# Batched quadratic-kernel attention with layer norm, followed by gated expert routing

A Trainium2 kernel in raw Bass, and a series of changes to it. Each change is traced through the code, then its result is given.

The first phase loops over 8 batches. In each, `pe` projects queries, keys and values and forms scores and weighted sums for 16 heads, while `act`, `dve` and `pool` square, mask and split the weights. Four heads form a group: `copy_sums` puts their numerators into `att` and their denominators, 32 rows per head, into one plane of `denoms`, `dve` inverts the plane, `act` spreads the inverses over `inverse` and over the plane itself, and `pool` multiplies `att` in `divide`. `pe` then projects `att`, the rows are normalised and stored, and router logits are kept for a second phase that gathers rows, runs the experts and scatters the results. All engines run their own queues, and counted semaphores such as `copied`, `inverted`, `spread`, `moved` and `divided` are what orders them.

## The inputs

The reference program's inputs, by name, type and shape:

~~~text
L0_attn_x: float32 [8, 512, 256]
L0_attn_Wq: float32 [256, 256]
L0_attn_Wk: float32 [256, 256]
L0_attn_Wv: float32 [1024, 256]
L0_attn_Wk_enc: float32 [256, 256]
L0_attn_Wv_enc: float32 [1024, 256]
L0_attn_Wout: float32 [256, 1024]
L0_ffn_w1: float32 [8, 256, 1024]
L0_ffn_b1: float32 [8, 1024]
L0_ffn_w2: float32 [8, 1024, 256]
L0_ffn_b2: float32 [8, 256]
L0_ffn_wr: float32 [256, 8]
L0_ffn_br: float32 [8]
~~~

## The kernel

This version passes the check below. Parts that the changes do not touch are left out, as marked.

~~~python
from contextlib import ExitStack
import numpy as np
import concourse.bass as bass
from concourse import mybir
F32 = mybir.dt.float32
F32R = mybir.dt.float32r
BF16 = mybir.dt.bfloat16
I32 = mybir.dt.int32
ALU = mybir.AluOpType
ACT = mybir.ActivationFunctionType
AX = mybir.AxisListType
P = 128
B, N, D = 8, 512, 256
H, FD, HD = 16, 16, 64
NT = N // P
KD = D // P
PAIRS = H // 2
PM = 4
NK = N + P
E, I = 8, 1024
TOK = B * N
TT = TOK // P
IC = I // P
SLOTS = TT + E - 1
CQ = float(1.0 / (4.0 * np.sqrt(2.0)))
HALF_ROOT = float(np.sqrt(0.5))
EPS_Z, EPS_LN = 1e-12, 1e-5
SKIP = 2 * TOK
BLOCKS = [(NT, 0, 0), (0, 0, 512), (1, 128, 1024), (3, 384, 1408), (2, 256, 1536)]
HALVES = [(0, 1024), (1024, 1792)]
XP = 8
ONES = 32
GROUPS = PAIRS // 2
ATT = 4
X_HEADS = (5, 6, 7, 7, 10, 11, 14, 15)
RING = 2
U_Q, U_K, U_KE, U_V, U_HEAD = 0, 1, 2, 3, 8
USES = U_HEAD + 2 * H
def attention_and_experts(nc, xT_in, x_in, wqk_in, wv_in, wo_in, w1_in, b1_in, w2_in, b2_in, wr_in, br_in, out):
    ybuf = nc.dram_tensor("attention_rows", [TOK + 1, D], F32).ap()
    with ExitStack() as ctx:
        def sem(name):
            return ctx.enter_context(nc.semaphore(name))
        logits = ctx.enter_context(nc.sbuf_tensor("logits", [P, TT, E], F32))
        ident = ctx.enter_context(nc.sbuf_tensor("ident", [P, P], F32))
        attention(nc, sem, xT_in, x_in, wqk_in, wv_in, wo_in, wr_in, br_in, ybuf, logits, ident)
        experts(nc, sem, w1_in, b1_in, w2_in, b2_in, ybuf, logits, ident, out)
def attention(nc, sem, xT_in, x_in, wqk_in, wv_in, wo_in, wr_in, br_in, ybuf, logits, ident):
    with ExitStack() as ctx:
        def sb(name, shape, dt=F32):
            return ctx.enter_context(nc.sbuf_tensor(name, shape, dt))
        def ps(name, shape):
            return ctx.enter_context(nc.psum_tensor(name, shape, F32))
        wqk_h, wqk_l = sb("wqk_h", [P, 3, KD, D], F32R), sb("wqk_l", [P, 3, KD, D], F32R)
        wv_h, wv_l = sb("wv_h", [P, 2, KD, I], F32R), sb("wv_l", [P, 2, KD, I], F32R)
        wo = sb("wo", [P, PAIRS, D])
        wr = sb("wr", [P, KD, E])
        br = sb("br", [P, E])
# ... lines 59 to 64 left out
        weights_h, weights_l = sb("weights_h", [P, 2, 1792], F32R), sb("weights_l", [P, 2, 1792], F32R)
        values_h = sb("values_h", [P, NT + 1, H, HD + ONES], F32R)
        values_l = sb("values_l", [P, NT + 1, H, HD], F32R)
        att = sb("att", [P, ATT, N])
        denoms = sb("denoms", [P, 2, N])
        inverse = sb("inverse", [P, N])
        y = sb("y", [P, NT, D])
        xT = y[:, :, :].rearrange("p t d -> p (t d)").rearrange("p (k n) -> p k n", k=KD)
# ... lines 73 to 77 left out
        rstd = sb("rstd", [P, NT])
        zrow = denoms[0:1, 0, 0:D]
        slot = [ps("slot0", [P, 1024]), ps("slot1", [P, 1024])]
        osum = [ps("osum0", [P, N]), ps("osum1", [P, N])]
# ... lines 82 to 87 left out
        masks = sem("masks")
        xT_loaded, xrow_loaded = sem("xT_loaded"), sem("xrow_loaded")
        x_split = sem("x_split")
        slot_full = sem("slot_full")
        slot_free = [sem("slot_free0"), sem("slot_free1")]
        qk_hi, qk_lo = sem("qk_hi"), sem("qk_lo")
        op_ready = [sem(f"op_ready{i}") for i in range(RING)]
        v_hi = sem("v_hi")
        squared, masked, parts = sem("squared"), sem("masked"), sem("parts")
        w_hi = [sem("w_hi0"), sem("w_hi1")]
        o_full, copied, divided, att_used = sem("o_full"), sem("copied"), sem("divided"), sem("att_used")
        inverted, spread = sem("inverted"), sem("spread")
        moved = sem("moved")
        y_step, rstd_step, y_ready = sem("y_step"), sem("rstd_step"), sem("y_ready")
        turned, yT_ready = sem("turned"), sem("yT_ready")
        logits_full, logits_read = sem("logits_full"), sem("logits_read")
        y_stored = sem("y_stored")
        pool_passed, dve_passed, sp_passed = sem("pool_passed"), sem("dve_passed"), sem("sp_passed")
        CHUNKS = [(0, 0), (0, 1), (0, 2), (1, 0), (1, 1), (1, 2), (1, 3)]
        STEPS = 1 + 2 * NT
        FREED = U_HEAD // 2
        def use(it, u):
            return it * USES + u
        def batches(eng, body):
            body(0, True, False)
            with eng.Fori(1, B - 1) as it:
                body(it, False, False)
            body(B - 1, False, True)
        block = ctx.enter_context(nc.Block())
        @block.sync
        def _(sp):
            sp.dma_start(xT[:, :, :], xT_in[0]).then_inc(xT_loaded, 16)
            for n, (kind, c) in enumerate(CHUNKS):
                if n >= 2:
                    sp.wait_ge(w_split, 2 * (n - 1))
                src = wqk_in[:, c, :] if kind == 0 else wv_in[:, c, :]
                sp.dma_start(raw[:, n % 2, 0:src.shape[1]], src).then_inc(w_loaded[n % 2], 16)
            sp.dma_start(wo[:, :, :], wo_in).then_inc(small_loaded, 16)
            sp.dma_start(wr[:, :, :], wr_in).then_inc(small_loaded, 16)
# ... lines 127 to 129 left out
            def body(it, first, last):
                sp.wait_ge(qk_hi, it * 3 + 3)
                sp.wait_ge(qk_lo, it * 3 + 3)
                for p in range(PAIRS):
                    m, r = p // PM, 32 * (p % PM)
                    if p >= RING:
                        sp.wait_ge(slot_full, use(it, U_HEAD + 4 * (p - RING) + 4))
                    elif not first:
                        sp.wait_ge(slot_full, use(it, U_HEAD + 4 * (p - RING + PAIRS) + 4) - USES)
                    for c in range(4):
                        sp.dma_start(kop[32 * c:32 * c + 32, p % RING, :].bitcast(F32),
                                     (kh, kl, kh, kl)[c][r:r + 32, m, :].bitcast(F32)).then_inc(op_ready[p % RING], 16)
                        for s in range(0, 32, FD):
                            sp.dma_start(qop[32 * c + s:32 * c + s + FD, p % RING, s // FD, :].bitcast(F32),
                                         (qh, ql, ql, qh)[c][r + s:r + s + FD, m, :].bitcast(F32))\
                                .then_inc(op_ready[p % RING], 16)
                    if p == 1 and not first:
                        store(it - 1)
                    if p == 2 and not last:
                        if not first:
                            sp.wait_ge(y_stored, it * 16)
                            sp.sem_inc(sp_passed, 1)
                            sp.wait_ge(turned, it)
                        sp.dma_start(xT[:, :, :], xT_in[it + 1]).then_inc(xT_loaded, 16)
                sp.wait_ge(parts, it * (2 * H) + 2 * H)
                sp.dma_start(xrow[:, :, :], x_in[it]).then_inc(xrow_loaded, 16)
            def store(it):
                sp.wait_ge(y_ready, it * NT + NT)
                sp.dma_start(ybuf[1:TOK + 1, :].rearrange("(b t p) d -> b p t d", p=P, t=NT)[it],
                             y[:, :, :]).then_inc(y_stored, 16)
            batches(sp, body)
            store(B - 1)
            sp.wait_ge(y_stored, 16 * B)
            sp.wait_ge(small_loaded, 64)
        @block.gpsimd
        def _(pool):
            pool.memset(zrow, 0.0).then_inc(zeroed, 1)
            pool.memset(qop[:, :, :, :].bitcast(F32), 0.0).then_inc(zeroed, 1)
            pool.memset(ident[:, :], 0.0).then_inc(masks, 1)
            pool.memset(values_h[:, :, :, HD:HD + ONES].bitcast(F32), 1.0).then_inc(consts, 1)
            pool.memset(eps[:, :], EPS_LN).then_inc(masks, 1)
            pool.memset(minus_half[:, :], -0.5).then_inc(masks, 1)
# ... lines 172 to 174 left out
            def split_x(b, n):
                if n == 0:
                    pool.wait_ge(xT_loaded, b * 16 + 16)
                    pool.sem_inc(pool_passed, 1)
                    if not (isinstance(b, int) and b == 0):
                        pool.wait_ge(slot_full, use(b, U_HEAD) - USES)
                        pool.sem_inc(pool_passed, 1)
                k, c = n * KD // XP, n % (XP // KD) * (KD * N // XP)
                cols = slice(c, c + KD * N // XP)
                pool.tensor_copy(xh[:, k, cols], xT[:, k, cols]).then_inc(x_split, 1)
                pool.wait_ge(x_split, b * (2 * XP) + (2 * n + 1))
                pool.tensor_tensor(xl[:, k, cols], xT[:, k, cols], xh[:, k, cols].bitcast(F32),
                                   ALU.subtract).then_inc(x_split, 1)
            for n in range(XP):
                split_x(0, n)
            def deviation(b):
                pool.wait_ge(y_step, b * STEPS + STEPS)
                pool.tensor_tensor(rstd[:, :], mv[:, :, 1], eps[:, :].to_broadcast([P, NT]),
                                   ALU.add).then_inc(rstd_step, 1)
                pool.wait_ge(rstd_step, b * 2 + 1)
                pool.tensor_tensor(rstd[:, :], rstd[:, :], minus_half[:, :].to_broadcast([P, NT]),
                                   ALU.pow).then_inc(rstd_step, 1)
            def body(it, first, last):
                def cut(k, a, blocks):
                    w = raw[:, k, a:a + blocks * P].rearrange("p (b c) -> p b c", b=blocks)
                    pool.affine_select(out=w, in_=w, compare_op=ALU.is_ge, fill=-0.5, base=0,
                                       pattern=[[0, blocks], [1, P]], channel_multiplier=-1).then_inc(masked, 1)
                def divide(p):
                    g = p // 2
                    if p % 2 == 0:
                        pool.wait_ge(spread, it * (3 * GROUPS) + (3 * g + 3))
                        by = inverse[:, :]
                    else:
                        by = denoms[:, g % 2, :]
                        pool.wait_ge(moved, it * (2 * GROUPS) + (2 * g + 2))
                    pool.tensor_tensor(att[:, p % ATT, :], att[:, p % ATT, :], by, ALU.mult).then_inc(divided, 1)
                if not first:
                    deviation(it - 1)
                for h in range(H):
                    pool.wait_ge(squared, it * (2 * H) + (2 * h + 1))
                    pool.sem_inc(pool_passed, 1)
                    cut(h % 2, 512, 1)
                    if h in (8, 12):
                        divide((h - 8) // 2)
                    pool.wait_ge(squared, it * (2 * H) + (2 * h + 2))
                    pool.sem_inc(pool_passed, 1)
                    cut(h % 2, 1024, 1)
                    cut(h % 2, 1408, 2)
                    if h in (9, 13):
                        divide((h - 7) // 2)
                    for n in range(XP):
                        if X_HEADS[n] == h and not last:
                            split_x(it + 1, n)
                divide(PAIRS - 4)
                divide(PAIRS - 3)
                divide(PAIRS - 2)
                divide(PAIRS - 1)
            batches(pool, body)
            deviation(B - 1)
        @block.scalar
        def _(act):
            def body(it, first, last):
                def square(h, half):
                        a, b = HALVES[half]
                        u = U_HEAD + 2 * h + half
                        act.wait_ge(slot_full, use(it, u) + 1)
                        if h >= 2 or not first:
                            act.wait_ge(parts, it * (2 * H) + (2 * h - 3 + half))
                        act.activation(raw[:, h % 2, a:b], slot[half][:, 0:b - a], ACT.Square,
                                       bias=HALF_ROOT).then_inc(squared, 1)
                def high_weights(h):
                    a, b = HALVES[1]
                    act.wait_ge(masked, it * (3 * H) + (3 * h + 3))
                    if h >= 2 or not first:
                        act.wait_ge(o_full, it * H + (h - 1))
                    act.activation(weights_h[:, h % 2, a:b], raw[:, h % 2, a:b], ACT.Identity,
                                   bias=0.5).then_inc(w_hi[1], 1)
                def copy_sums(h):
                    p, g, r = h // 2, h // 4, HD * (h % 2)
                    act.wait_ge(o_full, it * H + (h + 1))
                    if p >= ATT or not first:
                        act.wait_ge(att_used, it * PAIRS + (p - ATT + 1))
                    act.activation(att[r:r + HD, p % ATT, :], osum[h % 2][0:HD, :], ACT.Copy).then_inc(copied, 1)
                    if g >= 2 or not first:
                        act.wait_ge(divided, it * PAIRS + (2 * g - 2))
                    r += ONES * (p % 2)
                    act.activation(denoms[r:r + ONES, g % 2, :], osum[h % 2][HD:HD + ONES, :],
                                   ACT.Identity, bias=EPS_Z).then_inc(copied, 1)
                act.wait_ge(slot_full, use(it, U_Q) + 1)
                act.activation(qh[:, :, :], slot[0][:, :].rearrange("p (m n) -> p m n", m=2), ACT.Copy,
                               scale=CQ).then_inc(qk_hi, 1)
                act.wait_ge(slot_full, use(it, U_K) + 1)
                act.activation(kh[:, :, 0:N], slot[1][:, :].rearrange("p (m n) -> p m n", m=2),
                               ACT.Copy).then_inc(qk_hi, 1)
                act.wait_ge(slot_full, use(it, U_KE) + 1)
                act.activation(kh[:, :, N:NK], slot[0][:, 0:2 * P].rearrange("p (m n) -> p m n", m=2),
                               ACT.Copy).then_inc(qk_hi, 1)
                for t in range(NT + 1):
                    if t == 1 and not first:
                        spread_inverses(it - 1, GROUPS - 1)
                    act.wait_ge(slot_full, use(it, U_V + t) + 1)
                    if t == 0 and not first:
                        act.wait_ge(o_full, it * H)
                    act.activation(values_h[:, t, :, 0:HD],
                                   slot[(U_V + t) % 2][:, :].rearrange("p (h d) -> p h d", h=H),
                                   ACT.Copy).then_inc(v_hi, 1)
                for h in range(H):
                    if h >= 3:
                        copy_sums(h - 3)
                    square(h, 0)
                    if h >= 1:
                        high_weights(h - 1)
                    square(h, 1)
                    if h in (7, 11, 15):
                        spread_inverses(it, (h - 7) // 4)
                copy_sums(H - 3)
                high_weights(H - 1)
                copy_sums(H - 2)
                copy_sums(H - 1)
            def spread_inverses(b, g):
                act.wait_ge(inverted, b * GROUPS + (g + 1))
                if g > 0 or not (isinstance(b, int) and b == 0):
                    act.wait_ge(divided, b * PAIRS + (2 * g - 1))
                src = denoms[:, g % 2, :]
                act.activation(inverse[:, :], src, ACT.Copy).then_inc(spread, 1)
                act.wait_ge(spread, b * (3 * GROUPS) + (3 * g + 1))
                for r in (0, HD):
                    act.activation(inverse[r + ONES:r + HD, :], src[r:r + ONES, :], ACT.Copy).then_inc(spread, 1)
                act.wait_ge(spread, b * (3 * GROUPS) + (3 * g + 3))
                for r in (0, HD):
                    act.activation(src[r:r + ONES, :], src[r + ONES:r + HD, :], ACT.Copy).then_inc(moved, 1)
            batches(act, body)
            spread_inverses(B - 1, GROUPS - 1)
        @block.vector
        def _(dve):
            for n, (kind, c) in enumerate(CHUNKS):
                hi, lo = (wqk_h, wqk_l) if kind == 0 else (wv_h, wv_l)
                if kind == 0:
                    hi, lo = hi[:, c, :, :].rearrange("p k n -> p (k n)"), lo[:, c, :, :].rearrange("p k n -> p (k n)")
                else:
                    hi, lo = hi[:, c // 2, c % 2, :], lo[:, c // 2, c % 2, :]
                src = raw[:, n % 2, 0:hi.shape[1]]
                dve.wait_ge(w_loaded[n % 2], 16 * (n // 2 + 1))
                dve.tensor_copy(hi, src).then_inc(w_split, 1)
                dve.wait_ge(w_split, 2 * n + 1)
                dve.tensor_tensor(lo, src, hi.bitcast(F32), ALU.subtract).then_inc(w_split, 1)
            def body(it, first, last):
                def low(dst, src, factor, hi, n, free):
                    dve.wait_ge(qk_hi, it * 3 + n)
                    dve.scalar_tensor_tensor(dst, src, factor, hi.bitcast(F32), ALU.mult, ALU.subtract).then_inc(qk_lo, 1)
                    dve.wait_ge(qk_lo, it * 3 + n)
                    dve.sem_inc(slot_free[free], 1)
                def low_values(t):
                    dve.wait_ge(v_hi, it * (NT + 1) + (t + 1))
                    u = U_V + t
                    dve.tensor_tensor(values_l[:, t, :, :], slot[u % 2][:, :].rearrange("p (h d) -> p h d", h=H),
                                      values_h[:, t, :, 0:HD].bitcast(F32), ALU.subtract).then_inc(slot_free[u % 2], 1)
                def split_weights(h, k):
                        a, b = HALVES[k]
                        src = raw[:, h % 2, a:b]
                        if k == 0:
                            dve.wait_ge(masked, it * (3 * H) + (3 * h + 1))
                            if h >= 2 or not first:
                                dve.wait_ge(o_full, it * H + (h - 1))
                            dve.tensor_scalar(weights_h[:, h % 2, a:b], src, 0.5, None, ALU.add).then_inc(w_hi[0], 1)
                        dve.wait_ge(w_hi[k], it * H + (h + 1))
                        dve.scalar_tensor_tensor(weights_l[:, h % 2, a:b], src, 0.5,
                                                 weights_h[:, h % 2, a:b].bitcast(F32), ALU.add,
                                                 ALU.subtract).then_inc(parts, 1)
# ... lines 344 to 346 left out
                low(kl[:, :, N:NK], slot[0][:, 0:2 * P].rearrange(m2, m=2), 1.0, kh[:, :, N:NK], 3, 0)
                if not first:
                    invert(it - 1, GROUPS - 1)
                low_values(0)
                low_values(1)
                low_values(2)
                if not first:
                    residual(it - 1)
                    moments(it - 1)
                low_values(3)
                if not first:
                    normalise(it - 1)
                low_values(4)
                if not first:
                    turned_rows(it - 1)
                    logits_of(it - 1)
                for h in range(H):
                    split_weights(h, 0)
                    if h in (5, 9, 13):
                        invert(it, (h - 5) // 4)
                    split_weights(h, 1)
            def invert(b, g):
                dve.wait_ge(copied, b * (2 * H) + (8 * g + 8))
                dve.reciprocal(denoms[:, g % 2, :], denoms[:, g % 2, :]).then_inc(inverted, 1)
            def residual(b):
                dve.wait_ge(att_used, b * PAIRS + PAIRS)
                dve.wait_ge(xrow_loaded, b * 16 + 16)
                if not (isinstance(b, int) and b == 0):
                    dve.wait_ge(y_stored, b * 16)
                dve.tensor_tensor(y[:, :, :], ysum[:, :].rearrange("p (t d) -> p t d", t=NT), xrow[:, :, :],
                                  ALU.add).then_inc(y_step, 1)
            def moments(b):
                dve.wait_ge(y_step, b * STEPS + 1)
                for t in range(NT):
                    dve.bn_stats(stats[:, t, :], y[:, t, :]).then_inc(y_step, 1)
                dve.wait_ge(y_step, b * STEPS + (1 + NT))
                dve.sem_inc(dve_passed, 1)
                for t in range(NT):
                    dve.bn_aggr(mv[:, t, :], stats[:, t, :]).then_inc(y_step, 1)
            def normalise(b):
                dve.wait_ge(rstd_step, b * 2 + 2)
                for t in range(NT):
                    dve.tensor_scalar(y[:, t, :], y[:, t, :], mv[:, t, 0:1], rstd[:, t:t + 1], ALU.subtract,
                                      ALU.mult).then_inc(y_ready, 1)
            def turned_rows(b):
                dve.wait_ge(turned, b + 1)
                for k in range(2):
                    dve.tensor_copy(yT[:, 4 * k:4 * k + 4, :],
                                    osum[k][:, :].rearrange("p (t n) -> p t n", n=P)).then_inc(yT_ready, 1)
            def logits_of(b):
                dve.wait_ge(logits_full, b + 1)
                dve.tensor_tensor(logits[:, bass.ts(b, NT), :], osum[1][:, 0:NT * E].rearrange("p (t e) -> p t e", e=E),
                                  br[:, :].unsqueeze(1).to_broadcast([P, NT, E]), ALU.add).then_inc(logits_read, 1)
            batches(dve, body)
            invert(B - 1, GROUPS - 1)
            residual(B - 1)
            moments(B - 1)
            normalise(B - 1)
            turned_rows(B - 1)
            logits_of(B - 1)
        @block.tensor
        def _(pe):
            def three(dst, wh, wl, vh, vl):
                parts = [(wh, vh), (wh, vl), (wl, vh)]
                for n, (a, b) in enumerate((a, b) for a in range(3) for b in range(KD)):
                    last = pe.matmul(dst, parts[a][0](b), parts[a][1](b), start=(n == 0), stop=(n == 3 * KD - 1))
                return last
            def take(it, u):
                if u >= 2:
                    pe.wait_ge(slot_free[u % 2], it * FREED + u // 2)
                elif not (isinstance(it, int) and it == 0):
                    pe.wait_ge(squared, it * (2 * H))
            def turn_rows(b):
                pe.wait_ge(y_ready, b * NT + NT)
                pe.wait_ge(copied, b * (2 * H) + 2 * H)
                for t in range(NT):
                    for k in range(KD):
                        n = t * KD + k
                        last = pe.transpose(osum[n // 4][:, n % 4 * P:n % 4 * P + P], y[:, t, k * P:(k + 1) * P],
                                            ident[:, :])
                last.then_inc(turned, 1)
            def router(b):
                pe.wait_ge(yT_ready, b * 2 + 2)
                for t in range(NT):
                    for k in range(KD):
                        last = pe.matmul(osum[1][:, t * E:(t + 1) * E], yT[:, t * KD + k, :], wr[:, k, :],
                                         start=(k == 0), stop=(k == KD - 1))
                last.then_inc(logits_full, 1)
            def output(it, p):
                pe.wait_ge(divided, it * PAIRS + (p + 1))
                if p == 0 and not (isinstance(it, int) and it == 0):
                    pe.wait_ge(y_step, it * STEPS - (STEPS - 1))
                for t in range(NT):
                    last = pe.matmul(ysum[:, t * D:(t + 1) * D], att[:, p % ATT, t * P:(t + 1) * P], wo[:, p, :],
                                     start=(p == 0 and t % 2 == 0), stop=(p == PAIRS - 1), skip_group_check=True)
                    if t == NT - 1:
                        last.then_inc(att_used, 1)
            def body(it, first, last_batch):
                def project_qk(u, w, cols, sl):
                    take(it, u)
                    for m in range(2):
                        lo, hi = m * P, (m + 1) * P
                        last = three(slot[sl][:, m * cols:(m + 1) * cols],
                                     lambda k: wqk_h[:, w, k, lo:hi], lambda k: wqk_l[:, w, k, lo:hi],
                                     lambda k: xh[:, k, 0:cols], lambda k: xl[:, k, 0:cols])
                    last.then_inc(slot_full, 1)
                def project_values(t):
                    u, enc = U_V + t, int(t == NT)
                    a = 0 if enc else t * P
                    take(it, u)
                    for c in range(2):
                        last = three(slot[u % 2][:, c * 512:(c + 1) * 512],
                                     lambda k: xh[:, k, a:a + P], lambda k: xl[:, k, a:a + P],
                                     lambda k: wv_h[:, enc, k, c * 512:(c + 1) * 512],
                                     lambda k: wv_l[:, enc, k, c * 512:(c + 1) * 512])
                    last.then_inc(slot_full, 1)
                def scores(h, half):
                    p = h // 2
                    if h % 2 == 0 and half == 0:
                        pe.wait_ge(op_ready[p % RING], it * (192 * PAIRS // RING) + 192 * (p // RING + 1))
                    if h == 0:
                        pe.wait_ge(slot_free[half], it * FREED + FREED)
                    else:
                        pe.wait_ge(squared, it * (2 * H) + (2 * h + half - 1))
                    off = HALVES[half][0]
# ... lines 472 to 476 left out
                def weigh(h, half):
                    pe.wait_ge(parts, it * (2 * H) + (2 * h + half + 1))
                    if half == 0 and (h >= 2 or not first):
                        pe.wait_ge(copied, it * (2 * H) + (2 * h - 2))
                    if half == 0 and h == 1 and not first:
                        pe.wait_ge(logits_read, it)
                    for n, (j, q0, col) in enumerate(BLOCKS[2 * half:2 * half + 2 + half]):
                        vh = values_h[:, j, h, :]
                        wh, wl = weights_h[:, h % 2, col:col + N - q0], weights_l[:, h % 2, col:col + N - q0]
                        dst = osum[h % 2][0:HD + ONES, :]
                        pe.matmul(dst[:, q0:N], vh, wh, start=(half == 0 and n == 0), stop=False)
                        pe.matmul(dst[0:HD, q0:N], values_l[:, j, h, :], wh, start=False, stop=False)
                        last = pe.matmul(dst[:, q0:N], vh, wl, start=False, stop=(half == 1 and n == 2))
                    if half == 1:
                        last.then_inc(o_full, 1)
                if first:
                    pe.wait_ge(w_split, 6)
                pe.wait_ge(x_split, it * (2 * XP) + 2 * XP)
                project_qk(U_Q, 0, N, 0)
                project_qk(U_K, 1, N, 1)
                project_qk(U_KE, 2, P, 0)
                if first:
                    pe.wait_ge(w_split, 2 * len(CHUNKS))
                    pe.wait_ge(small_loaded, 64)
                    pe.wait_ge(consts, 2)
                for t in range(NT + 1):
                    project_values(t)
                    if t == 2 and not first:
                        last_output(it - 1)
                if not first:
                    turn_rows(it - 1)
                scores(0, 0)
                if not first:
                    router(it - 1)
                scores(0, 1)
# ... lines 512 to 521 left out
            def last_output(b):
                for p in range(PAIRS - 3, PAIRS):
                    output(b, p)
            batches(pe, body)
# ... lines 526 to 528 left out
def experts(nc, sem, w1_in, b1_in, w2_in, b2_in, ybuf, logits, ident, out):
    with ExitStack() as ctx:
        def sb(name, shape, dt=F32):
            return ctx.enter_context(nc.sbuf_tensor(name, shape, dt))
        def ps(name, shape):
            return ctx.enter_context(nc.psum_tensor(name, shape, F32))
# ... lines 535 to 551 left out
LOADED_EARLY = 2
def load_expert(sp, e, w1, w2, w1_in, w2_in, w_sem):
    sp.dma_start(w1[:, e, :, :], w1_in[:, e, :, :]).then_inc(w_sem[e % 2], 16)
    sp.dma_start(w2[:, e, :, :], w2_in[:, e, :, :]).then_inc(w_sem[e % 2], 16)
def route(nc, ctx, sem, w_seq, table_loaded, w_sem, routed, w1, w2, b1, b2, w1_in, w2_in, b1_in, b2_in,
          logits, row_index, out_index, gates, expert_of):
    def sb(name, shape, dt=F32):
        return ctx.enter_context(nc.sbuf_tensor(name, shape, dt))
    def ps(name, shape):
        return ctx.enter_context(nc.psum_tensor(name, shape, F32))
# ... lines 562 to 606 left out
    def _(sp):
        sp.dma_start(b1[:, :], b1_in).then_inc(table_loaded, 16)
        sp.dma_start(b2[:, :], b2_in.partition_broadcast(P)).then_inc(table_loaded, 16)
        for e in range(LOADED_EARLY):
            load_expert(sp, e, w1, w2, w1_in, w2_in, w_sem)
        sp.wait_ge(table_loaded, 32)
# ... lines 613 to 629 left out
    def _(act):
        act.wait_ge(exp_in, 1)
        act.activation(gate[:, :], second[:, :], ACT.Exp).then_inc(exp_out, 1)
    @block.tensor
    def _(pe):
        pe.wait_ge(made, 8)
        pe.wait_ge(counted, 1)
        flat = hotb[:, :, :].rearrange("p t e -> p (t e)")
        pe.matmul(ranks[:, :], before[:, :], flat, start=True, stop=True)
        pe.matmul(totals[:, :], ones[:, :], flat, start=True, stop=True).then_inc(counted, 1)
        pe.wait_ge(placed, 1)
        for t in range(TT):
            last = pe.matmul(found[:, :], in_row[:, t, :], carried[:, t, :, :].rearrange("p a s -> p (a s)"),
                             start=(t == 0), stop=(t == TT - 1))
        last.then_inc(found_all, 1)
    @block.vector
    def _(dve):
        n = [0]
        def after(op):
            n[0] += 1
            op.then_inc(step, 1)
            dve.wait_ge(step, n[0])
        def over_e(ap):
            return ap.unsqueeze(2).to_broadcast([P, TT, E])
        def over_t(ap):
            return ap.unsqueeze(1).to_broadcast([P, TT, E])
# ... lines 656 to 661 left out
        after(dve.tensor_copy(hotb[:, :, :], hot[:, :, :]))
        dve.sem_inc(counted, 1)
        after(dve.scalar_tensor_tensor(rest[:, :, :], hot[:, :, :], -3.0e38, logits[:, :, :], ALU.mult, ALU.add))
        after(dve.tensor_reduce(second[:, :], rest[:, :, :], AX.X, ALU.max))
        after(dve.tensor_tensor(second[:, :], second[:, :], top[:, :], ALU.subtract))
        dve.sem_inc(exp_in, 1)
        dve.wait_ge(counted, 2)
        by_tile = totals[:, :].rearrange("p (t e) -> p t e", e=E)
# ... lines 670 to 698 left out
        after(dve.tensor_scalar(gate[:, :], gate[:, :], 1.0, None, ALU.add))
        after(dve.reciprocal(gate[:, :], gate[:, :]))
        after(dve.tensor_tensor(carried[:, :, 0, :], in_slot[:, :, :],
                                token1[:, :].unsqueeze(2).to_broadcast([P, TT, SLOTS]), ALU.mult))
        after(dve.tensor_tensor(carried[:, :, 1, :], in_slot[:, :, :],
                                gate[:, :].unsqueeze(2).to_broadcast([P, TT, SLOTS]), ALU.mult))
        dve.sem_inc(placed, 1)
        after(dve.tensor_tensor(passed[:, :, :], count128[:, 0:SLOTS].unsqueeze(2).to_broadcast([P, SLOTS, E - 1]),
                                last_slot[:, 0:E - 1].unsqueeze(1).to_broadcast([P, SLOTS, E - 1]), ALU.is_ge))
# ... lines 708 to 714 left out
        after(dve.tensor_copy(out_index[:, :], index_f[:, :]))
        dve.sem_inc(routed, 1)
def run_experts(nc, ctx, sem, w_seq, w1, w2, b1, b2, row_index, out_index, gates, expert_of,
                ybuf, ident, out, w_sem, w1_in, w2_in):
    RING = 4
    UNROLL = 4
    PEELED = 3
    def sb(name, shape, dt=F32):
        return ctx.enter_context(nc.sbuf_tensor(name, shape, dt))
    def ps(name, shape):
        return ctx.enter_context(nc.psum_tensor(name, shape, F32))
# ... lines 726 to 752 left out
    NORM = 4
    FINAL = 4
    def steps(eng, body):
        for s in range(PEELED):
            body(s, s)
        loops = (SLOTS - PEELED - 1) // UNROLL
        with eng.Fori(0, loops) as i:
            for j in range(UNROLL):
                body(i * UNROLL + (PEELED + j), PEELED + j)
        for s in range(PEELED + loops * UNROLL, SLOTS):
            body(s, s)
    def expert(eng, s):
        return eng.value_load(expert_of[0:1, bass.ds(s, 1)], min_val=0, max_val=E - 1)
    block = ctx.enter_context(nc.Block())
    @block.sync
    def _(sp):
        for e in range(LOADED_EARLY, E):
            load_expert(sp, e, w1, w2, w1_in, w2_in, w_sem)
            sp.wait_ge(w_sem[(e - 1) % 2], 32 * ((e - 1) // 2 + 1))
            if e - 1 == LOADED_EARLY - 1:
                sp.sem_inc(w_seq, LOADED_EARLY)
            else:
                sp.sem_inc(w_seq, 1)
        sp.wait_ge(w_sem[(E - 1) % 2], 32 * ((E - 1) // 2 + 1))
        sp.sem_inc(w_seq, 1)
    @block.gpsimd
    def _(pool):
# ... lines 780 to 782 left out
        def gather(s, k):
            pool.tensor_copy(rows_col[:, k % RING:k % RING + 1], row_index[:, bass.ds(s, 1)]).then_inc(indexed, 1)
            pool.wait_ge(indexed, s + 1)
            pool.sem_inc(passed, 1)
            pool.indirect_dma_start(rows[:, k % RING, :], None, ybuf[:, :],
                                    bass.IndirectOffsetOnAxis(ap=rows_col[:, k % RING:k % RING + 1], axis=0))\
                .then_inc(gathered[k % RING], 16)
        def finish(s, k):
            p = k % 2
            if not (isinstance(s, int) and s < 2):
                pool.wait_ge(scattered[p], (s - p) * 8)
                pool.sem_inc(passed, 1)
            pool.tensor_copy(out_col[:, p:p + 1], out_index[:, bass.ds(s, 1)]).then_inc(final_step, 1)
            pool.wait_ge(norm_step, s * NORM + NORM)
# ... lines 797 to 802 left out
            pool.wait_ge(final_step, s * FINAL + 4)
            pool.sem_inc(passed, 1)
            pool.indirect_dma_start(out, bass.IndirectOffsetOnAxis(ap=out_col[:, p:p + 1], axis=0), final[:, p, :],
                                    None, bounds_check=TOK - 1, oob_is_err=False).then_inc(scattered[p], 16)
# ... lines 807 to 821 left out
    def _(act):
        def turn(s, k):
            act.wait_ge(turned_full, s + 1)
            if not (isinstance(s, int) and s < 2):
                act.wait_ge(up_full, s - 1)
            act.activation(rowsT[:, k % 2, :, :], turned[:, :].rearrange("p (k n) -> p k n", k=KD),
                           ACT.Copy).then_inc(rowsT_ready, 1)
        def body(s, k):
            if not (isinstance(s, int) and s == SLOTS - 1):
                turn(s + 1, k + 1)
            e = expert(act, s)
            act.wait_ge(upT_full, s + 1)
            if not (isinstance(s, int) and s < 2):
                act.wait_ge(down_full, s - 1)
            for c in range(IC):
                act.activation(active[:, k % 2, c, :], upT[:, c * P:(c + 1) * P], ACT.Gelu,
                               bias=b1[:, bass.ds(e * IC + c, 1)]).then_inc(active_ready, 1)
# ... lines 839 to 842 left out
        def residual(s, k):
            p = k % 2
            e = expert(dve, s)
            dve.wait_ge(down_full, s + 1)
            if not (isinstance(s, int) and s < 2):
                dve.wait_ge(final_step, s * FINAL - FINAL)
            dve.tensor_tensor(result[:, p, :], down[p][:, :], b2[:, bass.ds(e * D, D)], ALU.add).then_inc(down_read, 1)
            dve.wait_ge(down_read, s + 1)
            dve.scalar_tensor_tensor(result[:, p, :], result[:, p, :], gates[:, bass.ds(s, 1)], rows[:, k % RING, :],
                                     ALU.mult, ALU.add).then_inc(norm_step, 1)
            dve.wait_ge(norm_step, s * NORM + 1)
            dve.bn_stats(stats[:, p, :], result[:, p, :]).then_inc(norm_step, 1)
            dve.wait_ge(norm_step, s * NORM + 2)
            dve.sem_inc(dve_passed, 1)
            dve.bn_aggr(mv[:, p, :], stats[:, p, :]).then_inc(norm_step, 1)
            dve.wait_ge(norm_step, s * NORM + 3)
            dve.tensor_scalar(centred[:, p, :], result[:, p, :], mv[:, p, 0:1], None,
                              ALU.subtract).then_inc(norm_step, 1)
        def body(s, k):
            dve.wait_ge(up_full, s + 1)
            if not (isinstance(s, int) and s < 2):
                dve.wait_ge(upT_full, s - 1)
            dve.tensor_copy(inner[:, k % 2, :], up[:, :]).then_inc(inner_ready, 1)
            if not (isinstance(s, int) and s == 0):
                residual(s - 1, k - 1)
# ... lines 868 to 871 left out
        def turn(s, k):
            pe.wait_ge(gathered[k % RING], (s - k % RING) * (16 // RING) + 16)
            if not (isinstance(s, int) and s == 0):
                pe.wait_ge(rowsT_ready, s)
            for c in range(KD):
                last = pe.transpose(turned[:, c * P:(c + 1) * P], rows[:, k % RING, c * P:(c + 1) * P], ident[:, :])
            last.then_inc(turned_full, 1)
        def second(s, k):
            e = expert(pe, s)
            pe.wait_ge(active_ready, s * IC + IC)
            if not (isinstance(s, int) and s < 2):
                pe.wait_ge(down_read, s - 1)
            for c in range(IC):
                last = pe.matmul(down[k % 2][:, :], active[:, k % 2, c, :], w2[:, bass.ds(e, 1), c, :].rearrange(
                    "p o d -> p (o d)"), start=(c == 0), stop=(c == IC - 1))
            last.then_inc(down_full, 1)
# ... lines 888 to 912 left out
_OUT = (B, N, D)
def kernel(**inputs):
# ... lines 915 to 919 left out
    def by_row(w):
        return w.T.reshape(KD, P, w.shape[0]).transpose(1, 0, 2)
# ... lines 922 to 938 left out
    args = [nc.dram_tensor(k, v.shape, mybir.dt.from_np(v.dtype), kind="ExternalInput").ap() for k, v in arrays.items()]
    out = nc.dram_tensor("out", _OUT, F32, kind="ExternalOutput").ap()
# ... lines 941 to 944 left out
~~~

## The check

Each version is built for the chip and then run in the instruction-level simulator with its race detector on. The run must end, and the outputs must be finite and agree with the reference within bounds. A version can fail by a data race (a PSUM bank conflict among them), a semaphore race, a deadlock, NaN or inf, wrong values, a read of memory that it has not written, or a refusal by the build. The simulator fills memory that was never written with NaN and refuses most reads of bytes that still belong to an earlier tile.

## Change 1, to the kernel above

~~~diff
--- before.py
+++ after.py
@@ -97,7 +97,7 @@
         w_hi = [sem("w_hi0"), sem("w_hi1")]
         o_full, copied, divided, att_used = sem("o_full"), sem("copied"), sem("divided"), sem("att_used")
         inverted, spread = sem("inverted"), sem("spread")
-        moved = sem("moved")
+        moved, moved_act = sem("moved"), sem("moved_act")
         y_step, rstd_step, y_ready = sem("y_step"), sem("rstd_step"), sem("y_ready")
         turned, yT_ready = sem("turned"), sem("yT_ready")
         logits_full, logits_read = sem("logits_full"), sem("logits_read")
@@ -143,6 +143,8 @@
                             sp.dma_start(qop[32 * c + s:32 * c + s + FD, p % RING, s // FD, :].bitcast(F32),
                                          (qh, ql, ql, qh)[c][r + s:r + s + FD, m, :].bitcast(F32))\
                                 .then_inc(op_ready[p % RING], 16)
+                    if p in (4, 6, 7):
+                        move(it, (p - 3) // 2)
                     if p == 1 and not first:
                         store(it - 1)
                     if p == 2 and not last:
@@ -153,6 +155,10 @@
                         sp.dma_start(xT[:, :, :], xT_in[it + 1]).then_inc(xT_loaded, 16)
                 sp.wait_ge(parts, it * (2 * H) + 2 * H)
                 sp.dma_start(xrow[:, :, :], x_in[it]).then_inc(xrow_loaded, 16)
+            def move(it, g):
+                sp.wait_ge(spread, it * (3 * GROUPS) + (3 * g + 3))
+                for r in (0, HD):
+                    sp.dma_start(denoms[r:r + ONES, g % 2, :], denoms[r + ONES:r + HD, g % 2, :]).then_inc(moved, 16)
             def store(it):
                 sp.wait_ge(y_ready, it * NT + NT)
                 sp.dma_start(ybuf[1:TOK + 1, :].rearrange("(b t p) d -> b p t d", p=P, t=NT)[it],
@@ -206,7 +212,10 @@
                         by = inverse[:, :]
                     else:
                         by = denoms[:, g % 2, :]
-                        pool.wait_ge(moved, it * (2 * GROUPS) + (2 * g + 2))
+                        if g == GROUPS - 1:
+                            pool.wait_ge(moved_act, it * 2 + 2)
+                        else:
+                            pool.wait_ge(moved, it * (32 * (GROUPS - 1)) + (32 * g + 32))
                     pool.tensor_tensor(att[:, p % ATT, :], att[:, p % ATT, :], by, ALU.mult).then_inc(divided, 1)
                 if not first:
                     deviation(it - 1)
@@ -300,9 +309,10 @@
                 act.wait_ge(spread, b * (3 * GROUPS) + (3 * g + 1))
                 for r in (0, HD):
                     act.activation(inverse[r + ONES:r + HD, :], src[r:r + ONES, :], ACT.Copy).then_inc(spread, 1)
-                act.wait_ge(spread, b * (3 * GROUPS) + (3 * g + 3))
-                for r in (0, HD):
-                    act.activation(src[r:r + ONES, :], src[r + ONES:r + HD, :], ACT.Copy).then_inc(moved, 1)
+                if g == GROUPS - 1:
+                    act.wait_ge(spread, b * (3 * GROUPS) + (3 * g + 3))
+                    for r in (0, HD):
+                        act.activation(src[r:r + ONES, :], src[r + ONES:r + HD, :], ACT.Copy).then_inc(moved_act, 1)
             batches(act, body)
             spread_inverses(B - 1, GROUPS - 1)
         @block.vector
~~~

The change moves the `denoms` row copies of every group but the last from `act` to DMAs that `sp` issues in `move`, and gives the last group's copies their own semaphore, `moved_act`. Two things are to be checked: whether `sp` can always get past each wait on `spread` in `move`, and whether each count of `moved` that `divide` awaits means that its own group's two DMAs have landed.

`sp` calls `move(it, g)` behind the operand DMAs of pairs 4, 6 and 7, for g = 0, 1 and 2, and waits there for `spread` 3, 6 and 9 past `it * 12`. `act` raises these after `square(7, 1)`, `square(11, 1)` and `square(15, 1)`. Heads up to 7, 11 and 15 use pairs up to 3, 5 and 7, whose `kop` and `qop` DMAs `sp` has already issued. No wait asks for work that `sp` still holds back, and count `3 * g + 3` includes both quarter reads of `src`.

Each group adds 2 x 16 = 32 to `moved`, 96 per batch, and `divide` waits for 32, 64 and 96. By the Trainium skill's DMA page only full counts show that data has landed, so a later group must not fill an earlier count. Before group 1, `act` passes `copy_sums(8)`, which waits for `divided` 2, so `divide(1)` is through its `moved` wait. `copy_sums(12)` waits for 4 before group 2, and the next batch's group 0 waits for `divide(6)`, which follows `divide(5)`. Group 3 raises `moved_act` twice per batch, as awaited.

Verdict: it passes the check.

Result: the version passed the check.

## Change 2, on top of change 1

~~~diff
--- before.py
+++ after.py
@@ -310,7 +310,6 @@
                 for r in (0, HD):
                     act.activation(inverse[r + ONES:r + HD, :], src[r:r + ONES, :], ACT.Copy).then_inc(spread, 1)
                 if g == GROUPS - 1:
-                    act.wait_ge(spread, b * (3 * GROUPS) + (3 * g + 3))
                     for r in (0, HD):
                         act.activation(src[r:r + ONES, :], src[r + ONES:r + HD, :], ACT.Copy).then_inc(moved_act, 1)
             batches(act, body)
~~~

The change removes the wait on `spread` that stood in `spread_inverses` before the last group's two copies inside `denoms`. Two things are to be checked: whether the reads of `src[r:r + ONES, :]` into `inverse` are ordered before the copies that overwrite those rows, and whether `moved_act` and `spread` still cover all that the last two calls of `divide` read.

For the last group, g = 3, `spread_inverses` issues three activations that read `src`: the whole plane into `inverse[:, :]`, then `src[0:32]` and `src[64:96]` into rows 32 to 63 and 96 to 127 of `inverse`. The only wait among them, `act.wait_ge(spread, b * (3 * GROUPS) + (3 * g + 1))`, covers the first. The next instruction writes `src[0:32]` from `src[32:64]`. Between the quarter read of `src[0:32]` and this write `act` waits on nothing, so only queue order separates them, and the write to `denoms` races with the read.

`divide(6)` waits for `spread` 12, which includes both quarter reads, and `divide(7)` waits for `moved_act` `it * 2 + 2`, which includes both copies. What `pool` reads is covered; the fault lies wholly inside `act`.

By the Trainium skill's ScalarE page back-to-back ACTIVATEs overlap by about 93 ns, and the 512-element read at r = `HD` stands between, so on a chip the first read should be over before the write starts. The check's race detector still requires a wait for it.

Verdict: it fails with a data race.

Result: the version failed with a data race.

~~~text
RaceCondition: Single-core race (core 0)
WRITE(denoms) without proper synchronization with prior op READ(denoms) which is Activation instruction #103, but this WRITE is only synchronized with Activation instructions through #102.
Prior Instruction I-1685 : ACT Activation wait:S[spread]>=R[Activation_tmp_1682] out=[dt.float32@inverse_set+16384:[[512, 32], [1, 512]]] in=[dt.float32@denoms_set+512:[[1024, 32], [1, 512]], 0, 1, 0] func=ActivationFunctionType.Copy  update:S[spread]++1
Current Instruction I-1687 : ACT Activation out=[dt.float32@denoms_set+512:[[1024, 32], [1, 512]]] in=[dt.float32@denoms_set+33280:[[1024, 32], [1, 512]], 0, 1, 0] func=ActivationFunctionType.Copy  update:S[moved_act]++1
~~~

## Change 3, on top of change 1

~~~diff
--- before.py
+++ after.py
@@ -143,8 +143,6 @@
                             sp.dma_start(qop[32 * c + s:32 * c + s + FD, p % RING, s // FD, :].bitcast(F32),
                                          (qh, ql, ql, qh)[c][r + s:r + s + FD, m, :].bitcast(F32))\
                                 .then_inc(op_ready[p % RING], 16)
-                    if p in (4, 6, 7):
-                        move(it, (p - 3) // 2)
                     if p == 1 and not first:
                         store(it - 1)
                     if p == 2 and not last:
@@ -155,10 +153,6 @@
                         sp.dma_start(xT[:, :, :], xT_in[it + 1]).then_inc(xT_loaded, 16)
                 sp.wait_ge(parts, it * (2 * H) + 2 * H)
                 sp.dma_start(xrow[:, :, :], x_in[it]).then_inc(xrow_loaded, 16)
-            def move(it, g):
-                sp.wait_ge(spread, it * (3 * GROUPS) + (3 * g + 3))
-                for r in (0, HD):
-                    sp.dma_start(denoms[r:r + ONES, g % 2, :], denoms[r + ONES:r + HD, g % 2, :]).then_inc(moved, 16)
             def store(it):
                 sp.wait_ge(y_ready, it * NT + NT)
                 sp.dma_start(ybuf[1:TOK + 1, :].rearrange("(b t p) d -> b p t d", p=P, t=NT)[it],
@@ -309,10 +303,12 @@
                 act.wait_ge(spread, b * (3 * GROUPS) + (3 * g + 1))
                 for r in (0, HD):
                     act.activation(inverse[r + ONES:r + HD, :], src[r:r + ONES, :], ACT.Copy).then_inc(spread, 1)
-                if g == GROUPS - 1:
-                    act.wait_ge(spread, b * (3 * GROUPS) + (3 * g + 3))
-                    for r in (0, HD):
+                act.wait_ge(spread, b * (3 * GROUPS) + (3 * g + 3))
+                for r in (0, HD):
+                    if g == GROUPS - 1:
                         act.activation(src[r:r + ONES, :], src[r + ONES:r + HD, :], ACT.Copy).then_inc(moved_act, 1)
+                    else:
+                        act.dma_start(src[r:r + ONES, :], src[r + ONES:r + HD, :]).then_inc(moved, 16)
             batches(act, body)
             spread_inverses(B - 1, GROUPS - 1)
         @block.vector
~~~

The change removes `move` from `sp` and has `act` issue the same `denoms` DMAs at the end of `spread_inverses` for every group but the last. Two things are to be checked: whether the reads of `src` into `inverse` have finished before a DMA overwrites those rows, and whether each `moved` count in `divide` can be reached only by DMAs of its own and earlier groups.

In `spread_inverses` the wait for `spread` at `3 * g + 3` now stands before the `for r in (0, HD)` loop for every group. A group increments `spread` three times: the whole-plane read of `src` and the two quarter reads. Later increments sit behind this wait on the same queue, so the count needs all three. `act` issues the DMAs only then, and their source rows were inverted before the wait on `inverted` let the call begin. The two DMAs use rows 0 to 63 and 64 to 127, which do not meet.

A group adds 2 x 16 = 32 to `moved`, a batch 96, and `divide` waits for 32, 64 and 96. Group 1's DMAs follow `copy_sums(8)`, which waits for `divided` 2, so `divide(1)` has passed `moved` 32. Group 2's follow `copy_sums(12)`, which waits for 4. The next batch's group 0 waits for `divided` `b * PAIRS - 1`, behind `divide(5)`. No later DMA can fill an earlier count, and `act` itself never waits on `moved`.

Verdict: it passes the check.

Result: the version passed the check.

## Change 4, on top of change 1

~~~diff
--- before.py
+++ after.py
@@ -97,7 +97,7 @@
         w_hi = [sem("w_hi0"), sem("w_hi1")]
         o_full, copied, divided, att_used = sem("o_full"), sem("copied"), sem("divided"), sem("att_used")
         inverted, spread = sem("inverted"), sem("spread")
-        moved, moved_act = sem("moved"), sem("moved_act")
+        moved_pool, moved_act = sem("moved_pool"), sem("moved_act")
         y_step, rstd_step, y_ready = sem("y_step"), sem("rstd_step"), sem("y_ready")
         turned, yT_ready = sem("turned"), sem("yT_ready")
         logits_full, logits_read = sem("logits_full"), sem("logits_read")
@@ -143,8 +143,6 @@
                             sp.dma_start(qop[32 * c + s:32 * c + s + FD, p % RING, s // FD, :].bitcast(F32),
                                          (qh, ql, ql, qh)[c][r + s:r + s + FD, m, :].bitcast(F32))\
                                 .then_inc(op_ready[p % RING], 16)
-                    if p in (4, 6, 7):
-                        move(it, (p - 3) // 2)
                     if p == 1 and not first:
                         store(it - 1)
                     if p == 2 and not last:
@@ -155,10 +153,6 @@
                         sp.dma_start(xT[:, :, :], xT_in[it + 1]).then_inc(xT_loaded, 16)
                 sp.wait_ge(parts, it * (2 * H) + 2 * H)
                 sp.dma_start(xrow[:, :, :], x_in[it]).then_inc(xrow_loaded, 16)
-            def move(it, g):
-                sp.wait_ge(spread, it * (3 * GROUPS) + (3 * g + 3))
-                for r in (0, HD):
-                    sp.dma_start(denoms[r:r + ONES, g % 2, :], denoms[r + ONES:r + HD, g % 2, :]).then_inc(moved, 16)
             def store(it):
                 sp.wait_ge(y_ready, it * NT + NT)
                 sp.dma_start(ybuf[1:TOK + 1, :].rearrange("(b t p) d -> b p t d", p=P, t=NT)[it],
@@ -208,15 +202,22 @@
                 def divide(p):
                     g = p // 2
                     if p % 2 == 0:
-                        pool.wait_ge(spread, it * (3 * GROUPS) + (3 * g + 3))
+                        pool.wait_ge(spread, it * (4 * GROUPS) + (4 * g + 4))
                         by = inverse[:, :]
                     else:
                         by = denoms[:, g % 2, :]
                         if g == GROUPS - 1:
                             pool.wait_ge(moved_act, it * 2 + 2)
                         else:
-                            pool.wait_ge(moved, it * (32 * (GROUPS - 1)) + (32 * g + 32))
+                            pool.wait_ge(moved_pool, it * (2 * GROUPS - 2) + (2 * g + 2))
                     pool.tensor_tensor(att[:, p % ATT, :], att[:, p % ATT, :], by, ALU.mult).then_inc(divided, 1)
+                def move(g, k):
+                    if k == 0:
+                        pool.wait_ge(spread, it * (4 * GROUPS) + (4 * g + 4))
+                        pool.sem_inc(pool_passed, 1)
+                    r = HD * k
+                    pool.tensor_copy(denoms[r:r + ONES, g % 2, :],
+                                     denoms[r + ONES:r + HD, g % 2, :]).then_inc(moved_pool, 1)
                 if not first:
                     deviation(it - 1)
                 for h in range(H):
@@ -225,16 +226,22 @@
                     cut(h % 2, 512, 1)
                     if h in (8, 12):
                         divide((h - 8) // 2)
+                    if h in (9, 13):
+                        move((h - 9) // 4, 1)
                     pool.wait_ge(squared, it * (2 * H) + (2 * h + 2))
                     pool.sem_inc(pool_passed, 1)
                     cut(h % 2, 1024, 1)
                     cut(h % 2, 1408, 2)
+                    if h in (8, 12):
+                        move((h - 8) // 4, 0)
                     if h in (9, 13):
                         divide((h - 7) // 2)
                     for n in range(XP):
                         if X_HEADS[n] == h and not last:
                             split_x(it + 1, n)
                 divide(PAIRS - 4)
+                move(GROUPS - 2, 0)
+                move(GROUPS - 2, 1)
                 divide(PAIRS - 3)
                 divide(PAIRS - 2)
                 divide(PAIRS - 1)
@@ -305,12 +312,12 @@
                 if g > 0 or not (isinstance(b, int) and b == 0):
                     act.wait_ge(divided, b * PAIRS + (2 * g - 1))
                 src = denoms[:, g % 2, :]
-                act.activation(inverse[:, :], src, ACT.Copy).then_inc(spread, 1)
-                act.wait_ge(spread, b * (3 * GROUPS) + (3 * g + 1))
                 for r in (0, HD):
-                    act.activation(inverse[r + ONES:r + HD, :], src[r:r + ONES, :], ACT.Copy).then_inc(spread, 1)
+                    for o in (0, ONES):
+                        act.activation(inverse[r + o:r + o + ONES, :], src[r:r + ONES, :],
+                                       ACT.Copy).then_inc(spread, 1)
                 if g == GROUPS - 1:
-                    act.wait_ge(spread, b * (3 * GROUPS) + (3 * g + 3))
+                    act.wait_ge(spread, b * (4 * GROUPS) + (4 * g + 4))
                     for r in (0, HD):
                         act.activation(src[r:r + ONES, :], src[r + ONES:r + HD, :], ACT.Copy).then_inc(moved_act, 1)
             batches(act, body)
~~~

The change gives the `denoms` copies of all groups but the last to `pool` as `tensor_copy` steps counted by `moved_pool`, and fills `inverse` with four quarter-height activations per group. Two things are to be checked: whether every wait on `spread` agrees with four increments per group, and whether `move` overwrites `denoms` rows only after `act` has read them and before `divide` reads them.

`spread_inverses` now issues four activations per group, each adding 1 to `spread`, so a batch adds 16. `divide`, `move` and the last group's wait all use `4 * GROUPS` and `4 * g + 4`. The counts agree.

`move(g, 0)` waits for `4 * g + 4`, which includes every read of `src` by `act`, and `divide(2g + 1)` waits for `moved_pool` `2 * g + 2`, with 6 per batch. Against `act` and `divide` the order holds.

What remains is `pool` against itself. At h = 8 in batch 0, `cut(h % 2, 1408, 2)` rewrites `raw` in place on 128 partitions, and `move(0, 0)` comes next, reading rows 32 to 63 into rows 0 to 31. Core 0, serving rows 0 to 15, thus reads partitions 32 to 47, which are core 2's. By the Trainium skill's GPSIMD page consecutive Pool instructions are no barrier between cores, so core 2 may still be in the cut then. The cut touches `raw` and not `denoms`, but the check counts two cores reading the same 16 partitions at once as a race, so a completion wait is needed. `squared` 18 covers cuts through `masked` 24, `spread` 4 through 21; this cut is the 27th. Both cores can be in those partitions at once.

Verdict: it fails with a data race.

Result: the version failed with a data race.

~~~text
RaceCondition: Serialization hazard (Pool instruction with Q7 core 2 reading SBUF partitions 32-47 then Pool instruction with Q7 core 0 reading SBUF partitions 32-47): the earlier instruction is Pool instruction #64 and engine Pool is only synchronized with Pool instructions through #59 when the current instruction issues; two Q7 cores both reading, or both writing, the same 16 SBUF partitions at the same time can corrupt data and hang the Pool engine (seen on trn2 hardware). Make the Pool engine wait for the earlier instruction's completion before it issues the current one.
Earlier instruction:
[cut]
~~~
